# Softmax row sums for the lower triangle of the symmetric attention, and their place in the deferred transposed-share stage

A Trainium2 kernel in Tile, reviewed for correctness before it was run.

## The reference

~~~python
import numpy as np
import jax
import jax.numpy as jnp
def _softmax(x, axis=-1):
    return jax.nn.softmax(x, axis=axis)
def _gelu(x):
    return jax.nn.gelu(x, approximate=True)
def _silu(x):
    return jax.nn.silu(x)
def _sigmoid(x):
    return jax.nn.sigmoid(x)
def _layernorm(x, axis=-1, eps=1e-5):
    m = jnp.mean(x, axis=axis, keepdims=True)
    v = jnp.var(x, axis=axis, keepdims=True)
    return (x - m) / jnp.sqrt(v + eps)
def _scatter_add(tgt, idx, src, axis=0):
    return tgt.at[idx].add(src)
def _segment_sum(src, seg, n):
    return jax.ops.segment_sum(src, seg, n)
kernel_name = 'mk_conv_attn_hybrid_d2_conv_nhwc128_90e233'
def setup_inputs(seed: int = 0):
    np.random.seed(seed)
    _w = jnp.asarray
    def _rec_inputs():
        import jax
        import jax.numpy as jnp
        _gk = jax.random.key(seed)
        x = -0.0005207 + 1.001 * jax.random.normal(jax.random.fold_in(_gk, 1), (4, 32, 128, 128), jnp.float32)
        return x
    x = _rec_inputs()
    def _L0_conv_setup():
        import jax, jax.numpy as jnp
        import numpy as np
        R = 2
        key = jax.random.key(seed)
        k1, k2 = jax.random.split(key)
        x = jax.random.normal(k1, (4, 32, 128, 128), dtype=jnp.float32)
        gamma = jax.random.normal(k2, (1,), dtype=jnp.float32)
        return {'x': x, 'gamma': gamma}
    _L0_conv_all = _L0_conv_setup()
    _L0_conv_in = {k: v for k, v in _L0_conv_all.items() if k in ('gamma', )}
    del _L0_conv_all
    def _L1_attn_setup():
        import jax, jax.numpy as jnp
        import numpy as np
        B, N, D = (8, 8192, 128)
        H, KQ = (8, 64)
        key = jax.random.key(seed)
        k1, k2, k3, k4 = jax.random.split(key, 4)
        std = 0.02
        x = jax.random.normal(k1, (B, N, D), dtype=jnp.float32)
        Wk = jax.random.normal(k2, (H, KQ, D), dtype=jnp.float32) * std
        Wq = jax.random.normal(k3, (H, KQ, D), dtype=jnp.float32) * std
        Wv = jax.random.normal(k4, (H, D, D), dtype=jnp.float32) * std
        return {'x': x, 'Wk': Wk, 'Wq': Wq, 'Wv': Wv}
    _L1_attn_all = _L1_attn_setup()
    _L1_attn_in = {k: v for k, v in _L1_attn_all.items() if k in ('Wk', 'Wq', 'Wv', )}
    del _L1_attn_all
    def _L1_ffn_setup():
        import jax, jax.numpy as jnp
        import numpy as np
        B, N, D, C, E, K = (8, 8192, 128, 128, 8, 2)
        key = jax.random.key(seed)
        k0, k1, k2 = jax.random.split(key, 3)
        x = jax.random.normal(k0, (B, N, D), dtype=jnp.float32)
        router_w = jax.random.normal(k1, (D, E), dtype=jnp.float32) * 0.05
        router_b = jnp.zeros((E,), dtype=jnp.float32)
        expert_w = jax.random.normal(k2, (E, D, C), dtype=jnp.float32) * (1.0 / np.sqrt(D))
        expert_b = jnp.zeros((E, C), dtype=jnp.float32)
        return {'x': x, 'router_w': router_w, 'router_b': router_b, 'expert_w': expert_w, 'expert_b': expert_b}
    _L1_ffn_all = _L1_ffn_setup()
    _L1_ffn_in = {k: v for k, v in _L1_ffn_all.items() if k in ('router_w', 'router_b', 'expert_w', 'expert_b', )}
    del _L1_ffn_all
    return {
        "x": x,
        "L0_conv_gamma": _L0_conv_in["gamma"],
        "L1_attn_Wk": _L1_attn_in["Wk"],
        "L1_attn_Wq": _L1_attn_in["Wq"],
        "L1_attn_Wv": _L1_attn_in["Wv"],
        "L1_ffn_router_w": _L1_ffn_in["router_w"],
        "L1_ffn_router_b": _L1_ffn_in["router_b"],
        "L1_ffn_expert_w": _L1_ffn_in["expert_w"],
        "L1_ffn_expert_b": _L1_ffn_in["expert_b"],
    }
def reference(x, L0_conv_gamma, L1_attn_Wk, L1_attn_Wq, L1_attn_Wv, L1_ffn_router_w, L1_ffn_router_b, L1_ffn_expert_w, L1_ffn_expert_b):
    import jax
    import jax.numpy as jnp
    def _L0_conv_ref(x, gamma):
        import jax, jax.numpy as jnp
        import numpy as np
        R = 2
        B, C, H, W = x.shape
        h, w = (H // R, W // R)
        xs = x.reshape(B, C, h, R, w, R).transpose(0, 1, 3, 5, 2, 4).reshape(B, C * R * R, h, w)
        hw = h * w
        q = xs.reshape(B, C * R * R, hw)
        energy = jnp.einsum('bci,bcj->bij', q, q)
        d = jnp.sqrt(jnp.diagonal(energy, axis1=1, axis2=2))
        energy = energy / (d[:, :, None] * d[:, None, :])
        attn = jax.nn.softmax(energy, axis=-1)
        out = jnp.einsum('bcj,bij->bci', q, attn).reshape(B, C * R * R, h, w)
        out = gamma * out + xs
        out = out.reshape(B, C, R, R, h, w).transpose(0, 1, 4, 2, 5, 3).reshape(B, C, H, W)
        return out
    def _L1_attn_ref(x, Wk, Wq, Wv):
        import jax, jax.numpy as jnp
        import numpy as np
        B, N, D = (8, 8192, 128)
        H, KQ = (8, 64)
        K = jnp.einsum('bnd,hkd->bhnk', x, Wk)
        Q = jnp.einsum('bnd,hkd->bhnk', x, Wq)
        V = jnp.einsum('bnd,hed->bhne', x, Wv)
        KtV = jnp.einsum('bhnk,bhne->bhke', K, V)
        out = jnp.einsum('bhnk,bhke->bne', Q, KtV)
        return out
    def _L1_ffn_ref(x, router_w, router_b, expert_w, expert_b):
        import jax, jax.numpy as jnp
        import numpy as np
        B, N, D, C, E, K = (8, 8192, 128, 128, 8, 2)
        router_probs = jax.nn.softmax(x @ router_w + router_b, axis=-1)
        top_p, top_i = jax.lax.top_k(router_probs, K)
        top_p = top_p / jnp.sum(top_p, axis=-1, keepdims=True)
        expert_out = jnp.einsum('bnd,edc->bnec', x, expert_w) + expert_b
        gathered = jnp.take_along_axis(expert_out, top_i[..., None], axis=2)
        return jnp.einsum('bnk,bnkc->bnc', top_p, gathered)
    def _gn(v, G=32, eps=1e-5):
        B_, H_, W_, C_ = v.shape
        g = v.reshape(B_, H_, W_, G, C_ // G)
        m = jnp.mean(g, axis=(1, 2, 4), keepdims=True)
        s = jnp.var(g, axis=(1, 2, 4), keepdims=True)
        return ((g - m) / jnp.sqrt(s + eps)).reshape(v.shape)
    def _ln_c(v, eps=1e-6):
        m = jnp.mean(v, axis=-1, keepdims=True)
        s = jnp.var(v, axis=-1, keepdims=True)
        return (v - m) / jnp.sqrt(s + eps)
    def _ln_t(v, eps=1e-5):
        m = jnp.mean(v, axis=-1, keepdims=True)
        s = jnp.var(v, axis=-1, keepdims=True)
        return (v - m) / jnp.sqrt(s + eps)
    def _to_tokens(v):
        B_, H_, W_, C_ = v.shape
        return v.reshape(B_, H_ * W_, C_)
    def _from_tokens(t, like):
        return t.reshape(like.shape)
    x = _L0_conv_ref(x, L0_conv_gamma)
    t = _to_tokens(x)
    t = t + _L1_attn_ref(_ln_t(t), L1_attn_Wk, L1_attn_Wq, L1_attn_Wv)
    t = t + _L1_ffn_ref(_ln_t(t), L1_ffn_router_w, L1_ffn_router_b, L1_ffn_expert_w, L1_ffn_expert_b)
    x = _from_tokens(t, x)
    return x
~~~

## The kernel before

This version passed the check below.

~~~python
from contextlib import ExitStack
from itertools import chain
import concourse.bass as bass
import concourse.tile as tile
from concourse import mybir
from concourse.bass import ts
from concourse.masks import make_identity
from concourse._compat import with_exitstack
F32 = mybir.dt.float32
AF = mybir.ActivationFunctionType
ALU = mybir.AluOpType
AX = mybir.AxisListType
PSUM = bass.MemoryType.PSUM
@with_exitstack
def kernel_body(
    ctx: ExitStack,
    tc: tile.TileContext,
    x: bass.AP,
    gamma: bass.AP,
    wk: bass.AP,
    wq: bass.AP,
    wv: bass.AP,
    router_w: bass.AP,
    router_b: bass.AP,
    expert_w: bass.AP,
    expert_b: bass.AP,
    out: bass.AP,
):
    nc = tc.nc
    P = 128
    B, C, H, W = x.shape
    N = (H // 2) * (W // 2)
    NB = N // P
    CH = 512
    NCH = N // CH
    NJ = CH // P
    HW2 = W // 2
    KT = 32
    S = 32
    NH, KQ, D = wk.shape
    E = router_w.shape[1]
    const = ctx.enter_context(tc.tile_pool(name="const", bufs=1))
    xin = ctx.enter_context(tc.tile_pool(name="xin", bufs=2))
    qpool = ctx.enter_context(tc.tile_pool(name="qpool", bufs=5))
    npool = ctx.enter_context(tc.tile_pool(name="npool", bufs=11))
    big1 = ctx.enter_context(tc.tile_pool(name="big1", bufs=1))
    opool = ctx.enter_context(tc.tile_pool(name="opool", bufs=NCH + 2))
    ppool = ctx.enter_context(tc.tile_pool(name="ppool", bufs=5))
    fpool = ctx.enter_context(tc.tile_pool(name="fpool", bufs=2))
    gpool = ctx.enter_context(tc.tile_pool(name="gpool", bufs=3))
    work = ctx.enter_context(tc.tile_pool(name="work", bufs=2))
    stat = ctx.enter_context(tc.tile_pool(name="stat", bufs=2))
    ps_e = ctx.enter_context(tc.tile_pool(name="ps_e", bufs=2, space=PSUM))
    ps_o = ctx.enter_context(tc.tile_pool(name="ps_o", bufs=1, space=PSUM))
    ps_g = ctx.enter_context(tc.tile_pool(name="ps_g", bufs=1, space=PSUM))
    ps_t = ctx.enter_context(tc.tile_pool(name="ps_t", bufs=2, space=PSUM))
    ps_y = ctx.enter_context(tc.tile_pool(name="ps_y", bufs=2, space=PSUM))
    def psum_t(name):
        return ps_t.tile([P, CH], F32, tag="pt", name=name)
    ident = const.tile([P, P], F32, tag="ident", name="ident")
    make_identity(nc, ident)
    neg_half = const.tile([P, 1], F32, tag="neg_half", name="neg_half")
    nc.gpsimd.memset(neg_half, -0.5)
    ones = const.tile([P, 1], F32, tag="ones", name="ones")
    nc.gpsimd.memset(ones, 1.0)
    rank = const.tile([P, 1, E], F32, tag="rank", name="rank")
    for e in range(E):
        nc.gpsimd.memset(rank[:, :, e : e + 1], float(E - e))
    gam = const.tile([P, 1], F32, tag="gam", name="gam")
    rw_sb = const.tile([P, E], F32, tag="rw", name="rw_sb")
    rb_sb = const.tile([P, 1, E], F32, tag="rb", name="rb_sb")
    ew_sb = const.tile([P, E, D], F32, tag="ew", name="ew_sb")
    eb_sb = const.tile([E, D], F32, tag="eb", name="eb_sb")
    at_sb = const.tile([P, NH, D], F32, tag="at", name="at_sb")
    wvT = const.tile([P, NH * D], F32, tag="wvT", name="wvT")
    def pow_neg_half(dst, src):
        nc.gpsimd.tensor_tensor(dst, src, neg_half.to_broadcast(list(src.shape)), ALU.pow)
    def load_weights():
        nc.scalar.dma_start(gam, gamma.partition_broadcast(P))
        nc.scalar.dma_start(rb_sb[:, 0, :], router_b.partition_broadcast(P))
        nc.scalar.dma_start(rw_sb, router_w)
        nc.scalar.dma_start(eb_sb, expert_b)
        nc.scalar.dma_start(ew_sb, expert_w.rearrange("e d c -> d e c"))
    def setup_weights():
        raw = big1.tile([P, 3, NH, D], F32, tag="xn", name="raw_w")
        wk_sb, wq_sb, wv_sb = raw[:KQ, 0], raw[:KQ, 1], raw[:, 2]
        nc.scalar.dma_start(wk_sb, wk.rearrange("h k d -> k h d"))
        nc.scalar.dma_start(wq_sb, wq.rearrange("h k d -> k h d"))
        nc.scalar.dma_start(wv_sb, wv.rearrange("h e d -> e h d"))
        yield
        for g in range(NH // 4):
            pa = psum_t(f"pa_{g}")
            pv = psum_t(f"pv_{g}")
            for j in range(4):
                h = 4 * g + j
                nc.tensor.matmul(pa[:, ts(j, D)], wk_sb[:, h, :], wq_sb[:, h, :], start=True, stop=True)
                nc.tensor.transpose(pv[:, ts(j, D)], wv_sb[:, h, :], ident)
            nc.vector.tensor_copy(at_sb[:, 4 * g : 4 * g + 4, :], pa.rearrange("p (h d) -> p h d", d=D))
            nc.vector.tensor_copy(wvT[:, ts(g, CH)], pv)
            yield
    def tokens(ap, b):
        return ap[b].rearrange("c (s k r) w -> s r c k w", s=2, r=2)
    def load_tokens(dst, b, k0, nk):
        src = tokens(x, b)
        for s in range(2):
            for r1 in range(2):
                p0 = s * 64 + r1 * 32
                nc.sync.dma_start(dst[p0 : p0 + 32], src[s, r1, :, k0 : k0 + nk, :])
    def prep(b, kc, st):
        xx = xin.tile([P, 8, HW2, 2], F32, tag="xx", name=f"xx_{b}_{kc}")
        load_tokens(xx.rearrange("p k w r -> p k (w r)"), b, 8 * kc, 8)
        qT = qpool.tile([P, 2, NJ, P], F32, tag="qT", name=f"qT_{b}_{kc}")
        st.setdefault("qT", {})[2 * kc] = qT[:, 0]
        st["qT"][2 * kc + 1] = qT[:, 1]
        yield
        for g in range(2):
            pt = psum_t(f"ptq_{b}_{kc}_{g}")
            for jj in range(2):
                for r2 in range(2):
                    k = 4 * g + 2 * jj
                    nc.tensor.transpose(
                        pt[:, ts(2 * jj + r2, P)], xx[:, k : k + 2, :, r2].rearrange("p k w -> p (k w)"), ident
                    )
            nc.vector.tensor_copy(
                qT[:, :, 2 * g : 2 * g + 2, :].rearrange("p s j (r c) -> p (j r) s c", c=64),
                pt.rearrange("p (m s c) -> p m s c", s=2, c=64),
            )
            yield
        ss = stat.tile([P, 2 * NJ], F32, tag="ss", name=f"ss_{b}_{kc}")
        for s in range(2):
            sq = work.tile([P, NJ, P], F32, tag="sq", name=f"sq_{b}_{kc}_{s}", bufs=1)
            nc.vector.tensor_tensor(sq, qT[:, s], qT[:, s], ALU.mult)
            nc.vector.tensor_reduce(ss[:, ts(s, NJ)], sq, AX.X, ALU.add)
            yield
        rn = stat.tile([P, 2 * NJ, 1], F32, tag="rn", name=f"rn_{b}_{kc}")
        pow_neg_half(rn[:, :, 0], ss)
        yield
        for s in range(2):
            qs = work.tile([P, NJ, P], F32, tag="qs", name=f"qs_{b}_{kc}_{s}", bufs=2)
            nc.vector.tensor_tensor(qs, qT[:, s], rn[:, ts(s, NJ)].to_broadcast([P, NJ, P]), ALU.mult)
            pt = psum_t(f"ptn_{b}_{kc}_{s}")
            for j in range(NJ):
                nc.tensor.transpose(pt[:, ts(j, P)], qs[:, j, :], ident)
            qn = npool.tile([P, CH], F32, tag="qn", name=f"qn_{b}_{2 * kc + s}")
            nc.scalar.activation(qn, pt, AF.Copy)
            st.setdefault("qn", {})[2 * kc + s] = qn
            yield
    late = []
    def transposed_share(b, st, i, jc, G):
        pg = ps_g.tile([P, CH], F32, tag="pg", name=f"pg_{b}_{i}_{jc}")
        for ib in range(NJ):
            nc.tensor.matmul(
                pg, st["qT"][i][:, ib, :], G[:, ib].rearrange("p a j -> p (a j)"),
                start=(ib == 0), stop=(ib == NJ - 1),
            )
            if ib == NJ - 1:
                o = st["o"][jc].rearrange("p (j a c) -> p a j c", a=4, c=S)
                nc.vector.tensor_tensor(o, o, pg.rearrange("p (a j c) -> p a j c", a=4, c=S), ALU.add)
            yield
    def attend(b, st):
        qT, qn = st.setdefault("qT", {}), st.setdefault("qn", {})
        st["sums"] = sums = stat.tile([P, NB, NCH + 1], F32, tag="sums", name=f"sums_{b}")
        nc.gpsimd.memset(sums, 0.0)
        st["o"] = []
        for i in range(NCH):
            po = ps_o.tile([P, CH], F32, tag="po", name=f"po_{b}_{i}")
            pend = None
            col = None
            def values(pend, i=i, po=po):
                pr, t = pend
                nc.tensor.matmul(po, qT[t // NJ][:, t % NJ, :], pr, start=(t == 0), stop=(t == NJ * (i + 1) - 1))
            for jc in range(i + 1):
                off = jc < i
                if off:
                    F = fpool.tile([P, CH // S, NJ, S], F32, tag="F", name=f"F_{b}_{i}_{jc}")
                for j in range(NJ):
                    t = NJ * jc + j
                    pe = ps_e.tile([P, CH], F32, tag="pe", name=f"pe_{b}_{i}_{t}")
                    nc.tensor.matmul(pe, qn[jc][:, ts(j, P)], qn[i], start=True, stop=True)
                    pr = ppool.tile([P, CH], F32, tag="pr", name=f"pr_{b}_{i}_{t}")
                    nc.scalar.activation(pr, pe, AF.Exp, accum_out=sums[:, t, i : i + 1])
                    if pend is not None:
                        values(pend)
                    if off:
                        nc.vector.transpose(F[:, :, j, :], pr)
                        if t == 0:
                            col = work.tile([P, CH], F32, tag="col", name=f"col_{b}_{i}")
                        if t == 1:
                            nc.gpsimd.tensor_tensor(col, pend[0], pr, ALU.add)
                        elif t > 1:
                            nc.gpsimd.tensor_tensor(col, col, pr, ALU.add)
                    pend = (pr, t)
                    if late:
                        if next(late[0], "done") == "done":
                            late.pop(0)
                    yield
                if off:
                    G = gpool.tile([P, NJ, 4, P], F32, tag="G", name=f"G_{b}_{i}_{jc}")
                    blocks = F.rearrange("p (ib q) j c -> p q ib (j c)", q=4)
                    for a in range(4):
                        for q in range(4):
                            nc.sync.dma_start(G[ts(q, S), :, a, :], blocks[ts(a, S), q])
                    late.append(transposed_share(b, st, i, jc, G))
            values(pend)
            o = opool.tile([P, CH], F32, tag="o", name=f"o_{b}_{i}")
            nc.vector.tensor_copy(o, po)
            st["o"].append(o)
            if i > 0:
                pc = psum_t(f"pc_{b}_{i}")
                for j in range(NJ):
                    nc.tensor.matmul(pc[:, j : j + 1], col[:, ts(j, P)], ones, start=True, stop=True)
                nc.vector.tensor_copy(sums[:, ts(i, NJ), NCH], pc[:, :NJ])
    def finish_late():
        while late:
            for _ in late.pop(0):
                pass
    def close_attention(b, st):
        T = big1.tile([P, KT, D], F32, tag="T", name=f"T_{b}")
        st["T"] = T
        load_tokens(T, b, 0, KT)
        yield
        den = stat.tile([P, NB], F32, tag="den", name=f"den_{b}")
        nc.vector.tensor_reduce(den, st["sums"], AX.X, ALU.add)
        rd = stat.tile([P, NB], F32, tag="rd", name=f"rd_{b}")
        nc.vector.reciprocal(rd, den)
        nc.vector.tensor_scalar(rd, rd, gam, None, ALU.mult)
        yield
        for kc in range(NCH // 2):
            df = work.tile([P, 8, HW2, 2], F32, tag="df", name=f"df_{b}_{kc}", bufs=1)
            for s in range(2):
                ch = 2 * kc + s
                pb = psum_t(f"pbd_{b}_{ch}")
                for j in range(NJ):
                    blk = NJ * ch + j
                    nc.tensor.transpose(pb[:, ts(j, P)], rd[:, blk : blk + 1].to_broadcast([P, P]), ident)
                o = st["o"][ch]
                for r2 in range(2):
                    rows = slice(r2 * 64, r2 * 64 + 64)
                    nc.vector.tensor_tensor(
                        df[s * 64 : s * 64 + 64, :, :, r2],
                        o[rows].rearrange("p (k w) -> p k w", w=HW2),
                        pb[rows].rearrange("p (k w) -> p k w", w=HW2),
                        ALU.mult,
                    )
                yield
            tk = T[:, ts(kc, 8), :]
            nc.vector.tensor_tensor(tk, tk, df.rearrange("p k w r -> p k (w r)"), ALU.add)
            yield
    def norm_stats(T, nm):
        mv = stat.tile([P, KT, 2], F32, tag="mv", name=f"mv_{nm}")
        for g in range(KT // 8):
            bs = stat.tile([P, 8, 6], F32, tag="bs", name=f"bs_{nm}_{g}")
            for j in range(8):
                nc.vector.bn_stats(bs[:, j, :], T[:, 8 * g + j, :])
                nc.vector.bn_aggr(mv[:, 8 * g + j, :], bs[:, j, :])
            yield
        ve = stat.tile([P, KT], F32, tag="ve", name=f"ve_{nm}")
        nc.vector.tensor_scalar(ve, mv[:, :, 1], 1e-5, None, ALU.add)
        rs = stat.tile([P, KT], F32, tag="rs", name=f"rs_{nm}")
        pow_neg_half(rs, ve)
        return mv, rs
    def normalise(dst, T, k, mv, rs):
        nc.vector.tensor_scalar(dst, T[:, k, :], mv[:, k, 0:1], rs[:, k : k + 1], ALU.subtract, ALU.mult)
    def linear_attention(b, st):
        T = st["T"]
        mv, rs = yield from norm_stats(T, f"a{b}")
        xn = big1.tile([P, KT, D], F32, tag="xn", name=f"xn_{b}")
        pg = psum_t(f"pg_{b}")
        for g in range(KT // 4):
            for k in range(4 * g, 4 * g + 4):
                normalise(xn[:, k, :], T, k, mv, rs)
            for k in range(4 * g, 4 * g + 4):
                nc.tensor.matmul(pg[:, :D], xn[:, k, :], xn[:, k, :], start=(k == 0), stop=(k == KT - 1))
            yield
        gram = work.tile([P, D], F32, tag="gram", name=f"gram_{b}", bufs=1)
        nc.vector.tensor_copy(gram, pg[:, :D])
        yield
        gv = work.tile([P, NH, D], F32, tag="gv", name=f"gv_{b}", bufs=1)
        for g in range(NH // 4):
            py = ps_y.tile([P, CH], F32, tag="py", name=f"pgv_{b}_{g}")
            nc.tensor.matmul(py, gram, wvT[:, ts(g, CH)], start=True, stop=True)
            nc.vector.tensor_copy(gv[:, ts(g, 4), :], py.rearrange("p (h e) -> p h e", e=D))
            yield
        pm = psum_t(f"pm_{b}")
        for h in range(NH):
            nc.tensor.matmul(pm[:, :D], at_sb[:, h, :], gv[:, h, :], start=(h == 0), stop=(h == NH - 1))
        mat = work.tile([P, D], F32, tag="mat", name=f"mat_{b}", bufs=1)
        nc.vector.tensor_copy(mat, pm[:, :D])
        yield
        for g in range(KT // 4):
            pt = psum_t(f"ptx_{b}_{g}")
            for j in range(4):
                nc.tensor.transpose(pt[:, ts(j, P)], xn[:, 4 * g + j, :], ident)
            xnT = work.tile([P, CH], F32, tag="grp", name=f"xnT_{b}_{g}", bufs=3)
            nc.scalar.activation(xnT, pt, AF.Copy)
            yield
            pa = psum_t(f"pat_{b}_{g}")
            for j in range(4):
                nc.tensor.matmul(pa[:, ts(j, D)], xnT[:, ts(j, P)], mat, start=True, stop=True)
            tg = T[:, ts(g, 4), :]
            nc.vector.tensor_tensor(tg, tg, pa.rearrange("p (j d) -> p j d", d=D), ALU.add)
            yield
    def route(b, lg):
        sh = [P, KT, E]
        def wide(nm):
            return stat.tile(sh, F32, tag=nm, name=f"{nm}_{b}", bufs=1)
        def narrow(nm):
            return stat.tile([P, KT, 1], F32, tag=nm, name=f"{nm}_{b}", bufs=1)
        def top(nm, v):
            m, ms = narrow(f"m{nm}"), narrow(f"ms{nm}")
            oh = wide(f"oh{nm}")
            nc.vector.tensor_reduce(m, v, AX.X, ALU.max)
            nc.vector.tensor_tensor(oh, v, m.to_broadcast(sh), ALU.is_equal)
            nc.vector.tensor_tensor(oh, oh, rank.to_broadcast(sh), ALU.mult)
            nc.vector.tensor_reduce(ms, oh, AX.X, ALU.max)
            nc.vector.tensor_tensor(oh, oh, ms.to_broadcast(sh), ALU.is_equal)
            return m, oh
        mx, sm, dn = narrow("mx"), narrow("sm"), narrow("dn")
        pr, p2 = wide("prob"), lg
        nc.vector.tensor_reduce(mx, lg, AX.X, ALU.max)
        nc.vector.tensor_tensor(pr, lg, mx.to_broadcast(sh), ALU.subtract)
        nc.scalar.activation(pr, pr, AF.Exp)
        yield
        nc.vector.tensor_reduce(sm, pr, AX.X, ALU.add)
        nc.vector.reciprocal(sm, sm)
        nc.vector.tensor_tensor(pr, pr, sm.to_broadcast(sh), ALU.mult)
        m1, oh1 = top("1", pr)
        yield
        nc.vector.scalar_tensor_tensor(p2, oh1, -2.0, pr, ALU.mult, ALU.add)
        m2, oh2 = top("2", p2)
        yield
        nc.vector.tensor_tensor(dn, m1, m2, ALU.add)
        nc.vector.reciprocal(dn, dn)
        nc.vector.tensor_tensor(m1, m1, dn, ALU.mult)
        nc.vector.tensor_tensor(m2, m2, dn, ALU.mult)
        nc.vector.tensor_tensor(oh1, oh1, m1.to_broadcast(sh), ALU.mult)
        nc.vector.tensor_tensor(oh2, oh2, m2.to_broadcast(sh), ALU.mult)
        gate = stat.tile(sh, F32, tag="gate", name=f"gate_{b}")
        nc.vector.tensor_tensor(gate, oh1, oh2, ALU.add)
        yield
        return gate
    def experts(b, st):
        T = st["T"]
        mv, rs = yield from norm_stats(T, f"f{b}")
        xT = big1.tile([P, KT, P], F32, tag="xn", name=f"xT_{b}")
        lg = stat.tile([P, KT, E], F32, tag="lg", name=f"lg_{b}", bufs=1)
        for g in range(KT // 4):
            xg = work.tile([P, 4, D], F32, tag="grp", name=f"xg_{b}_{g}", bufs=3)
            for j in range(4):
                normalise(xg[:, j, :], T, 4 * g + j, mv, rs)
            pt = psum_t(f"ptf_{b}_{g}")
            for j in range(4):
                nc.tensor.transpose(pt[:, ts(j, P)], xg[:, j, :], ident)
            nc.scalar.activation(xT[:, ts(g, 4), :], pt.rearrange("p (j t) -> p j t", t=P), AF.Copy)
            yield
            pl = psum_t(f"pl_{b}_{g}")
            for j in range(4):
                nc.tensor.matmul(pl[:, ts(j, E)], xT[:, 4 * g + j, :], rw_sb, start=True, stop=True)
            nc.vector.tensor_tensor(
                lg[:, ts(g, 4), :],
                pl[:, : 4 * E].rearrange("p (j e) -> p j e", e=E),
                rb_sb.to_broadcast([P, 4, E]),
                ALU.add,
            )
            yield
        gate = yield from route(b, lg)
        dst = tokens(out, b)
        for g in range(KT // 4):
            pt = psum_t(f"ptg_{b}_{g}")
            for j in range(4):
                nc.tensor.transpose(pt[:E, ts(j, P)], gate[:, 4 * g + j, :], ident)
            gT = work.tile([E, CH], F32, tag="gT", name=f"gT_{b}_{g}", bufs=1)
            nc.vector.tensor_copy(gT, pt[:E, :])
            yield
            pb = psum_t(f"pbe_{b}_{g}")
            for j in range(4):
                nc.tensor.matmul(pb[:, ts(j, D)], gT[:, ts(j, P)], eb_sb, start=True, stop=True)
            acc = work.tile([P, 4, D], F32, tag="acc", name=f"acc_{b}_{g}", bufs=2)
            nc.vector.tensor_tensor(acc, T[:, ts(g, 4), :], pb.rearrange("p (j c) -> p j c", c=D), ALU.add)
            yield
            for j in range(4):
                k = 4 * g + j
                for half in range(E // 4):
                    py = ps_y.tile([P, CH], F32, tag="py", name=f"py_{b}_{k}_{half}")
                    nc.tensor.matmul(py, xT[:, k, :], ew_sb[:, ts(half, 4), :], start=True, stop=True)
                    for i in range(4):
                        e = 4 * half + i
                        nc.vector.scalar_tensor_tensor(
                            acc[:, j, :], py[:, ts(i, D)], gate[:, k, e : e + 1], acc[:, j, :], ALU.mult, ALU.add
                        )
                    yield
            for s in range(2):
                for r1 in range(2):
                    p0 = s * 64 + r1 * 32
                    nc.sync.dma_start(dst[s, r1, :, ts(g, 4), :], acc[p0 : p0 + 32])
    states = [{} for _ in range(B)]
    STEPS = NJ * NCH * (NCH + 1) // 2
    LAST = STEPS - NJ * NCH
    SIDE = 150
    first = prep(0, 0, states[0])
    next(first)
    load_weights()
    for _ in first:
        pass
    for b in range(B):
        streams = []
        if b == 0:
            for kc, begin, end in ((1, 0, 8), (2, 10, 26), (3, 30, 60)):
                streams.append((prep(0, kc, states[0]), begin, end, 9))
            streams.append((setup_weights(), 60, 70, 3))
        else:
            p = states[b - 1]
            work_left = chain(close_attention(b - 1, p), linear_attention(b - 1, p), experts(b - 1, p))
            streams.append((work_left, 4, 138, SIDE))
        if b + 1 < B:
            for kc, at in enumerate((96, 121, 128, 134)):
                streams.append((prep(b + 1, kc, states[b + 1]), at, at + 9, 9))
        done = [0] * len(streams)
        for t, _ in enumerate(attend(b, states[b])):
            for n, (steps, begin, end, count) in enumerate(streams):
                while t >= begin and done[n] * (end - begin) < (t + 1 - begin) * count:
                    next(steps, None)
                    done[n] += 1
        for steps, *_ in streams:
            for _ in steps:
                pass
    finish_late()
    last = states[B - 1]
    for _ in chain(close_attention(B - 1, last), linear_attention(B - 1, last), experts(B - 1, last)):
        pass
_INS = [
    "x",
    "L0_conv_gamma",
    "L1_attn_Wk",
    "L1_attn_Wq",
    "L1_attn_Wv",
    "L1_ffn_router_w",
    "L1_ffn_router_b",
    "L1_ffn_expert_w",
    "L1_ffn_expert_b",
]
_OUTS = [((4, 32, 128, 128), "float32")]
def kernel(**inputs):
    import numpy as _np
    import concourse.bacc as _bacc
    import concourse.tile as _tile
    from concourse import mybir as _mybir
    from concourse.bass_utils import run_bass_kernel_spmd as _run
    nc = _bacc.Bacc("TRN2", target_bir_lowering=False, num_devices=1)
    arrays, args = {}, []
    for name in _INS:
        a = _np.ascontiguousarray(inputs[name])
        arrays[f"in_{name}_dram"] = a
        args.append(nc.dram_tensor(f"in_{name}_dram", a.shape, _mybir.dt.from_np(a.dtype), kind="ExternalInput").ap())
    for i, (shape, dtype) in enumerate(_OUTS):
        dt = _mybir.dt.from_np(_np.dtype(dtype))
        args.append(nc.dram_tensor(f"out_{i}_dram", shape, dt, kind="ExternalOutput").ap())
    with _tile.TileContext(nc) as tc:
        kernel_body(tc, *args)
    r = _run(nc, [arrays], core_ids=[0])
    got = tuple(r.results[0][f"out_{i}_dram"] for i in range(len(_OUTS)))
    return got[0]
~~~

## The change

Attention weights are computed only for chunk pairs with jc ≤ i, and the mirrored half comes from transposed tiles G. The change takes the mirrored half's denominators from those G tiles: a ScalarE Copy with `accum_out` sums each row of `G[:, ib]` into `sums[:, NJ * i + ib, jc]`. This removes the GpSimd running column sum, the matmul against `ones`, and the zero fill of `sums`, whose shape becomes one column per chunk. Every entry of the [row block, chunk] table then has exactly one producer.

~~~diff
--- before.py
+++ after.py
@@ -60,10 +60,8 @@
     ident = const.tile([P, P], F32, tag="ident", name="ident")
     make_identity(nc, ident)
     neg_half = const.tile([P, 1], F32, tag="neg_half", name="neg_half")
     nc.gpsimd.memset(neg_half, -0.5)
-    ones = const.tile([P, 1], F32, tag="ones", name="ones")
-    nc.gpsimd.memset(ones, 1.0)
     rank = const.tile([P, 1, E], F32, tag="rank", name="rank")
     for e in range(E):
         nc.gpsimd.memset(rank[:, :, e : e + 1], float(E - e))
     gam = const.tile([P, 1], F32, tag="gam", name="gam")
@@ -152,21 +150,24 @@
             nc.tensor.matmul(
                 pg, st["qT"][i][:, ib, :], G[:, ib].rearrange("p a j -> p (a j)"),
                 start=(ib == 0), stop=(ib == NJ - 1),
             )
+            junk = work.tile([P, CH], F32, tag="junk", name=f"junk_{b}_{i}_{jc}_{ib}")
+            nc.scalar.activation(
+                junk, G[:, ib].rearrange("p a j -> p (a j)"), AF.Copy,
+                accum_out=st["sums"][:, NJ * i + ib, jc : jc + 1],
+            )
             if ib == NJ - 1:
                 o = st["o"][jc].rearrange("p (j a c) -> p a j c", a=4, c=S)
                 nc.vector.tensor_tensor(o, o, pg.rearrange("p (a j c) -> p a j c", a=4, c=S), ALU.add)
             yield
     def attend(b, st):
         qT, qn = st.setdefault("qT", {}), st.setdefault("qn", {})
-        st["sums"] = sums = stat.tile([P, NB, NCH + 1], F32, tag="sums", name=f"sums_{b}")
-        nc.gpsimd.memset(sums, 0.0)
+        st["sums"] = sums = stat.tile([P, NB, NCH], F32, tag="sums", name=f"sums_{b}")
         st["o"] = []
         for i in range(NCH):
             po = ps_o.tile([P, CH], F32, tag="po", name=f"po_{b}_{i}")
             pend = None
-            col = None
             def values(pend, i=i, po=po):
                 pr, t = pend
                 nc.tensor.matmul(po, qT[t // NJ][:, t % NJ, :], pr, start=(t == 0), stop=(t == NJ * (i + 1) - 1))
             for jc in range(i + 1):
@@ -182,14 +183,8 @@
                     if pend is not None:
                         values(pend)
                     if off:
                         nc.vector.transpose(F[:, :, j, :], pr)
-                        if t == 0:
-                            col = work.tile([P, CH], F32, tag="col", name=f"col_{b}_{i}")
-                        if t == 1:
-                            nc.gpsimd.tensor_tensor(col, pend[0], pr, ALU.add)
-                        elif t > 1:
-                            nc.gpsimd.tensor_tensor(col, col, pr, ALU.add)
                     pend = (pr, t)
                     if late:
                         if next(late[0], "done") == "done":
                             late.pop(0)
@@ -204,13 +199,8 @@
             values(pend)
             o = opool.tile([P, CH], F32, tag="o", name=f"o_{b}_{i}")
             nc.vector.tensor_copy(o, po)
             st["o"].append(o)
-            if i > 0:
-                pc = psum_t(f"pc_{b}_{i}")
-                for j in range(NJ):
-                    nc.tensor.matmul(pc[:, j : j + 1], col[:, ts(j, P)], ones, start=True, stop=True)
-                nc.vector.tensor_copy(sums[:, ts(i, NJ), NCH], pc[:, :NJ])
     def finish_late():
         while late:
             for _ in late.pop(0):
                 pass
~~~

## The check

The check is the build for the chip, then a run in the instruction-level simulator with its race detector on. The run must end, and the outputs must be finite and agree with the reference within bounds. The ways it can end:

A. it passes
B. a data race: two accesses to the same memory (SBUF, PSUM or DRAM) that nothing orders, a PSUM bank conflict among them
C. a semaphore race: a wait that different increments can meet, or an increment or clear that is not ordered with a wait and can change what the wait sees
D. deadlock or hang: instructions wait on each other for ever, whether the build finds the cycle, the simulator stops, or the run times out
E. NaN or inf turns up in an output or on the way
F. wrong values: finite, but they differ from the reference by more than the check allows
G. a read of memory that was never written or still holds another tile's data, or an access out of bounds
H. the build refuses the kernel: no space, an operand or instruction that the hardware rules do not allow, or a check of the builder such as low-precision accumulation
I. the chip stops the program with an error

## The review, before the run

**Coverage of `sums`.** The zero fill is gone, so every entry must be written before it is read. The Exp in `attend` writes `sums[:, t, i]` for t//4 ≤ i. The new Copy writes `sums[:, NJ*i+ib, jc]` for jc < i. Together they cover all 32 × 8 entries once.

The index is right. G[32q+x, ib, a, (j, y)] holds `pr_j[32a+y, 128·ib+32q+x]`, so a row of `G[:, ib]` sums over all 512 keys of chunk jc.

`accum_out` likely needs no zero seed.

**Order of the last writes against the reader (least trusted).** The reader is `nc.vector.tensor_reduce(den, st["sums"], AX.X, ALU.add)`, in the second segment of `close_attention`. Tile orders accesses as they are traced, so the Copy must be traced before this line. Before the change, `sums` was complete when `attend` ended. Now its lower half is filled from the `late` queue, which crosses the batch boundary.

- `attend` has 144 steps, and chunk i starts at step 2i(i+1).
- Item (i, jc) becomes available at 2i(i+1)+4jc+4.
- Each step makes one `next(late[0], "done")`. An item has four yields plus the call that returns "done", so it takes five steps, while off-diagonal items arrive every four.
- Items of i=5 run over steps 64–88, those of i=6 over 89–118. For i=7, (7,0) runs 119–123 and (7,4) runs 139–143.
- (7,5) and (7,6) remain when batch 0's `attend` ends. `finish_late()` stands outside the batch loop, so they carry over.
- In batch 1, (7,5) does its work at steps 0–3 and is popped at step 4. (7,6) works at steps 5–8.
- `streams.append((work_left, 4, 138, SIDE))`: at t=4 the test is `done*134 < 1*150`, true for done=0 and done=1. Two segments run: the T load, then the `den` reduce.

So the `den` reduce is traced at t=4 and the first Copy of (7,6) at step 5. `sums[:, 28:32, 6]` has no earlier writer. The later Copy becomes a write-after-read, correctly ordered behind the wrong read.

For batch 0 this is the first use of the `sums` slot, so those bytes are the simulator's NaN fill. `den[:, 28:32]` becomes NaN, then `rd`, the `df` of chunk 7, T and the output. Batches 1 and 2 repeat the pattern; batch 3 is saved by `finish_late()`.

The old code tolerated the backlog because only `o` depended on it. `o[6]` is read in segment 12, at t=13, after step 8.

**Checked and safe.**
- SBUF: `junk` (2 KiB × 2) replaces `col` (2 KiB × 2) in `work`; `sums` shrinks from 1152 to 1024 bytes and `ones` goes.
- PSUM: 2+1+1+2+2 = 8 banks, unchanged; the `pc` use of `ps_t` disappears.
- G slots: the matmul and the Copy both read G and both are tracked, so a slot is released after both. `junk` is written only by ScalarE.
- Races: Tile supplies the semaphores for every tile access, including the misplaced one.
- - Deadlock: the new Copy depends on G, on its slots and, where it is traced late, on the `den` reduce, with no cycle back to later work.
- Operands: all fp32, and the flattened `G[:, ib]` is the view the matmul already uses.
- Numerics: the same terms are summed in another order; only the missing entries matter.

**E against G.** The cause is a read of never-written bytes. The simulator fills such bytes with NaN and refuses only bytes of an earlier tile, so the first visible sign should be a NaN from the reduce. A report that names the unwritten read instead is the main alternative.

A 0.04, B 0.01, C 0.005, D 0.015, E 0.54, F 0.03, G 0.34, H 0.015, I 0.005

Forecast: E.

## The result

The version read memory that it had not written, or went out of bounds.

~~~text
RuntimeError: Attempt to read data for sbuf tensor sums_0_176 (id: 26) accessed memory that's partially uninitialized
~~~

## The repair

A later version passed the same check. Against the failing version:

~~~diff
--- before.py
+++ after.py
@@ -144,6 +144,8 @@
             st.setdefault("qn", {})[2 * kc + s] = qn
             yield
     late = []
+    clock = [0]
+    LAG = 4
     def transposed_share(b, st, i, jc, G):
         pg = ps_g.tile([P, CH], F32, tag="pg", name=f"pg_{b}_{i}_{jc}")
         for ib in range(NJ):
@@ -159,7 +161,7 @@
             if ib == NJ - 1:
                 o = st["o"][jc].rearrange("p (j a c) -> p a j c", a=4, c=S)
                 nc.vector.tensor_tensor(o, o, pg.rearrange("p (a j c) -> p a j c", a=4, c=S), ALU.add)
-            yield
+            yield "done" if ib == NJ - 1 else None
     def attend(b, st):
         qT, qn = st.setdefault("qT", {}), st.setdefault("qn", {})
         st["sums"] = sums = stat.tile([P, NB, NCH], F32, tag="sums", name=f"sums_{b}")
@@ -185,8 +187,9 @@
                     if off:
                         nc.vector.transpose(F[:, :, j, :], pr)
                     pend = (pr, t)
-                    if late:
-                        if next(late[0], "done") == "done":
+                    clock[0] += 1
+                    if late and late[0][0] <= clock[0]:
+                        if next(late[0][1], "done") == "done":
                             late.pop(0)
                     yield
                 if off:
@@ -195,14 +198,14 @@
                     for a in range(4):
                         for q in range(4):
                             nc.sync.dma_start(G[ts(q, S), :, a, :], blocks[ts(a, S), q])
-                    late.append(transposed_share(b, st, i, jc, G))
+                    late.append((clock[0] + LAG, transposed_share(b, st, i, jc, G)))
             values(pend)
             o = opool.tile([P, CH], F32, tag="o", name=f"o_{b}_{i}")
             nc.vector.tensor_copy(o, po)
             st["o"].append(o)
     def finish_late():
         while late:
-            for _ in late.pop(0):
+            for _ in late.pop(0)[1]:
                 pass
     def close_attention(b, st):
         T = big1.tile([P, KT, D], F32, tag="T", name=f"T_{b}")
@@ -401,7 +404,7 @@
         else:
             p = states[b - 1]
             work_left = chain(close_attention(b - 1, p), linear_attention(b - 1, p), experts(b - 1, p))
-            streams.append((work_left, 4, 138, SIDE))
+            streams.append((work_left, 9, 138, SIDE))
         if b + 1 < B:
             for kc, at in enumerate((96, 121, 128, 134)):
                 streams.append((prep(b + 1, kc, states[b + 1]), at, at + 9, 9))
~~~

## Which parts matter

Each of these was run through the same check:

- only the part of the repair at lines 147 to 147 (from `def transposed_share(b, st, i, jc, G):`) of the failing version: read memory that it had not written, or went out of bounds, as before
- only the part of the repair at lines 162 to 162 (from `yield`) of the failing version: passed the check
- only the part of the repair at lines 404 to 404 (from `streams.append((work_left, 4, 138, SIDE))`) of the failing version: passed the check

## Why

**The fault.** The change adds new writers for part of `sums`, and in batches 0 to 2 the last of those writers are traced after the only reader. `attend` no longer zero-fills `sums` or completes it by itself. Its lower half now comes from `accum_out=st["sums"][:, NJ * i + ib, jc : jc + 1]` inside `transposed_share`, which is advanced from the `late` queue. The only reader is `nc.vector.tensor_reduce(den, st["sums"], AX.X, ALU.add)`, which takes the whole [128, 32, 8] table. Tile orders accesses as they are traced, so a Copy traced after that line cannot supply its data.

**The count.**
- `attend` has 144 steps per batch, and chunk i starts at step 2i(i+1).
- Within a chunk, off-diagonal items are queued four steps apart. Each costs five calls, because four `yield`s do the work and a fifth call is spent only on learning that the generator is exhausted.
- The backlog reaches i=7, whose items start at step 119 instead of 116. The 25 steps left, 119 to 143, serve (7,0) to (7,4).
- (7,5) and (7,6) cross into batch 1, since `finish_late()` runs only after the batch loop. (7,5) works at steps 0–3 and is popped at step 4. (7,6) works at steps 5–8.
- `streams.append((work_left, 4, 138, SIDE))` runs two segments at t=4, because 0 < 150 and 134 < 150. The second is the `den` reduce.

At that point `sums_0[:, 28:32, 6]`, 4 of 256 entries per partition, has no writer. This fits "partially uninitialized" on `sums_0_176`. The message names neither the reading instruction nor the bytes; the code supplies those.

**What cures it.** Two lines of the repair each passed alone.
- Line 162, `yield "done" if ib == NJ - 1 else None`, hands back "done" together with the last work, so an item costs four steps. Arrivals and service then match, (7,6) works at steps 140–143, and the table is complete when `attend` ends. This removes the backlog itself.
- Line 404, beginning at 9 instead of 4, leaves the backlog but traces the reduce at t=9, one step after the last Copy at step 8. It is a real ordering, with little slack.

Neither silences the check, since both place the write before the read. Line 404 changes only when the reader's stream is traced. Its pass therefore rules out a wrong index, a missing `sums` entry, or an `accum_out` that needs the old zero fill.

**What does not.** Line 147, `clock = [0]` and `LAG = 4`, defines names that nothing uses by itself, and failed as before. The tuples in `late`, the clock increment and the `[1]` in `finish_late` only carry the lag. By the count, in the full repair the lag moves (7,6) to step 143 and steps 0–2 of batch 1, so it pushes writes later and cures nothing. With lines 162 and 404 unchanged it should still fail (not run).

**Not settled.** No run shows the lag hunks together without the rest of the repair. No run shows what values would have followed had the read been allowed. By the count a begin of 8 in line 404 would also suffice (not run).

## On a chip

By the code it would do harm: the late Copies are ordered after the reduce, so denominators for row blocks 28–31 in batches 0 to 2 would include whatever the slot held, either earlier contents of SBUF or an older batch's sums. The size of the error, and what SBUF holds at the start, are not shown.

## The review in hindsight

The review named the cause and the exact place, then chose E where the result was G. The deciding step was the count: five calls per item against four steps per arrival, two items left over, and "the `den` reduce is traced at t=4 and the first Copy of (7,6) at step 5". The single-line passes at 162 and 404 bear that out.

The letter went wrong at "The simulator fills such bytes with NaN and refuses only bytes of an earlier tile". The review took the fill to mean that a read of never-written bytes is let through, so that a NaN would be the first sign. The tool refused the read itself, calling the memory "partially uninitialized". No line of the kernel would have decided that. The review's own sentence "The cause is a read of never-written bytes" already described case G, and it gave G 0.34.

Its closing of the index map and of the missing zero seed held up: with line 162 or 404 alone, the same indices and the same absent memset passed.

## What to carry to other kernels

When a value gains a producer in a deferred queue, compare the trace position of the last deferred write with that of the first read, across the loop boundary and not only inside one trip. Count queue service exactly: a generator that needs one extra call to report its end takes five steps for four steps of work, and that alone builds a backlog when items arrive every four. When a zero fill is removed, check every entry for a writer before the read, and note that here the simulator refused the unwritten read itself.
